# A change to a kernel

A Trainium2 kernel in Tile for eight cores. Each change is traced through the code before it is run; then its result is given, and at the end why.

## The inputs

From the reference program:

~~~python
kernel_name = 'mk_adaln_d1_jaxref_r8_658952'
_drawn_inputs = setup_float32
def setup_float32(seed: int=0):
    np.random.seed(seed)
    _w = jnp.asarray
    def _L0_attn_setup():
        import jax, jax.numpy as jnp
        import numpy as np
        D = 128
        key = jax.random.key(0)
        k0, k1, k2, k3 = jax.random.split(key, 4)
        x = jax.random.normal(k0, (4, 256, D), dtype=jnp.float32)
        Wk = jax.random.normal(k1, (D, D), dtype=jnp.float32) * 0.02
        Wq = jax.random.normal(k2, (D, D), dtype=jnp.float32) * 0.02
        Wv = jax.random.normal(k3, (D, D), dtype=jnp.float32) * 0.02
        return {'x': x, 'Wk': Wk, 'Wq': Wq, 'Wv': Wv}
    _L0_attn_in = _L0_attn_setup()
    def _L0_ffn_setup():
        import jax, jax.numpy as jnp
        import numpy as np
        B, S, H, E, K = (2, 128, 128, 8, 2)
        F = 4 * H
        key = jax.random.key(0)
        ks = jax.random.split(key, 8)
        std = 0.02
        return {'x': jax.random.normal(ks[0], (B, S, H), jnp.float32), 'gate_w': jax.random.normal(ks[1], (E, H), jnp.float32) * (std / np.sqrt(H)), 'gate_bias': jnp.zeros((E,), jnp.float32), 'Wu': jax.random.normal(ks[2], (E, F, H), jnp.float32) * std, 'bu': jnp.zeros((E, F), jnp.float32), 'Wd': jax.random.normal(ks[3], (E, H, F), jnp.float32) * std, 'bd': jnp.zeros((E, H), jnp.float32), 'sWu': jax.random.normal(ks[4], (F, H), jnp.float32) * std, 'sbu': jnp.zeros((F,), jnp.float32), 'sWd': jax.random.normal(ks[5], (H, F), jnp.float32) * std, 'sbd': jnp.zeros((H,), jnp.float32)}
    _L0_ffn_in = _L0_ffn_setup()
    _L0_c = _w((lambda *s: np.random.randn(*s).astype(np.float32) * 0.05)(2, 128))
    _L0_wmod = _w((lambda *s: np.random.randn(*s).astype(np.float32) * 0.05)(128, 6 * 128) * 128 ** (-0.5))
    _d = {'L0_attn_x': _L0_attn_in['x'], 'L0_attn_Wk': _L0_attn_in['Wk'], 'L0_attn_Wq': _L0_attn_in['Wq'], 'L0_attn_Wv': _L0_attn_in['Wv'], 'L0_ffn_gate_w': _L0_ffn_in['gate_w'], 'L0_ffn_gate_bias': _L0_ffn_in['gate_bias'], 'L0_ffn_Wu': _L0_ffn_in['Wu'], 'L0_ffn_bu': _L0_ffn_in['bu'], 'L0_ffn_Wd': _L0_ffn_in['Wd'], 'L0_ffn_bd': _L0_ffn_in['bd'], 'L0_ffn_sWu': _L0_ffn_in['sWu'], 'L0_ffn_sbu': _L0_ffn_in['sbu'], 'L0_ffn_sWd': _L0_ffn_in['sWd'], 'L0_ffn_sbd': _L0_ffn_in['sbd'], 'L0_c': _L0_c, 'L0_wmod': _L0_wmod}
    _x0 = _d['L0_attn_x']
    _d['L0_attn_x'] = jax.random.normal(jax.random.fold_in(jax.random.key(0), 1), (2, 2048, 128), dtype=_x0.dtype)
    del _x0
    return _d
def setup_float32(seed=0):
    import zlib
    import numpy as np
    out = dict(_drawn_inputs(seed))
    spreads = {'L0_ffn_gate_bias': (0.0, 0.352),
     'L0_ffn_bu': (0.0, 0.8),
     'L0_ffn_bd': (0.0, 0.467),
     'L0_ffn_sbu': (0.0, 0.8),
     'L0_ffn_sbd': (0.0, 2.0)}
    factors = {'L0_attn_Wk': 8.0,
     'L0_attn_Wq': 8.0,
     'L0_attn_Wv': 8.0,
     'L0_ffn_gate_w': 5.202,
     'L0_ffn_Wu': 6.016,
     'L0_ffn_Wd': 5.437,
     'L0_ffn_sWu': 8.0,
     'L0_ffn_sWd': 8.0,
     'L0_c': 2.695,
     'L0_wmod': 2.765}
    for name, (base, spread) in spreads.items():
        noise = np.random.default_rng([zlib.crc32(name.encode()), seed]).standard_normal(out[name].shape)
        drawn = base * np.exp(spread * noise) if base else spread * noise
        out[name] = jnp.asarray(drawn.astype(out[name].dtype))
    for name, factor in factors.items():
        out[name] = (out[name] * factor).astype(out[name].dtype)
    return out
def setup_inputs():
    return {k: jnp.asarray(v).astype(jnp.bfloat16) for k, v in setup_float32(0).items()}
~~~

## The kernel

This version passes the check below.

~~~python
import numpy as np
import ml_dtypes
import concourse.bass as bass
from concourse import mybir
from concourse.libnrt import PhysicalAddress, get_dma_mask_from_physical, logical_to_physical_core_id
from contextlib import ExitStack
BF = mybir.dt.bfloat16
F32 = mybir.dt.float32
I32 = mybir.dt.int32
ALU = mybir.AluOpType
ACTF = mybir.ActivationFunctionType
AX = mybir.AxisListType
NEG = -1e30
def input_shard_spec():
    eight = ("core_a", "core_b", "hbm")
    return {
        "L0_attn_x": ("core_a", None, None),
        "L0_c": ("core_a", None),
        "L0_ffn_Wu": (eight, None, None),
        "L0_ffn_Wd": (eight, None, None),
    }
def _mask_table():
    def tok(i):
        return 256 * (i // 2) + 2 * np.arange(128) + (i % 2)
    t = np.zeros((4, 2, 128, 4, 128), np.float32)
    for j in range(4):
        q = 4 * np.arange(128) + j
        for i in range(4):
            bad = tok(i)[:, None] > q[None, :]
            t[j, 0, :, i, :] = np.where(bad, NEG, 0.0)
            t[j, 1, :, i, :] = np.where(bad.T, NEG, 0.0)
    return t.reshape(4, 2, 128, 512).astype(ml_dtypes.bfloat16)
def kernel(tc, ins, outs):
    nc = tc.nc
    x = ins["L0_attn_x"][0]
    out = outs[0]
    G8 = [list(range(8))]
    masks = nc.inline_tensor(_mask_table(), name="mask_table")
    with ExitStack() as es:
        cp = es.enter_context(tc.tile_pool(name="cp", bufs=1))
        wp = es.enter_context(tc.tile_pool(name="wp", bufs=3))
        psA = es.enter_context(tc.psum_pool(name="psA", bufs=3))
        psB = es.enter_context(tc.psum_pool(name="psB", bufs=3))
        psO = es.enter_context(tc.psum_pool(name="psO", bufs=2))
        ET = mybir.EngineType
        ALL = {ET.PE, ET.Activation, ET.DVE, ET.Pool, ET.SP}
        manual = ExitStack()
        manual.enter_context(tc.manual_schedule(engines=ALL))
        ident = cp.tile([128, 128], BF, name="ident")
        nc.gpsimd.memset(ident[:], 0.0)
        nc.gpsimd.affine_select(
            out=ident[:], in_=ident[:], compare_op=ALU.not_equal, fill=1.0, base=0,
            pattern=[[-1, 128]], channel_multiplier=1,
        )
        epsT = cp.tile([128, 1], F32, name="epsT")
        nc.gpsimd.memset(epsT[:], 1e-5)
        identP = cp.tile([128, 128], BF, name="identP")
        nc.gpsimd.tensor_scalar(identP[:], ident[:], -1.0 / 128.0, None, ALU.add)
        cT = cp.tile([128, 1], BF, name="cT")
        xg = [cp.tile([128, 4, 128], BF, name=f"xg{g}") for g in range(4)]
        wmod = cp.tile([128, 768], BF, name="wmod")
        wqkv = cp.tile([128, 3, 128], BF, name="wqkv")
        def load_x(eng, g):
            eng.dma_start(
                out=xg[g][:].rearrange("p (b u) d -> p b u d", u=2),
                in_=x[512 * g : 512 * (g + 1), :].rearrange("(b p u) d -> p b u d", p=128, u=2),
            )
        nc.scalar.preload_act_table_set("natural_log_exp_and_others")
        nc.scalar.dma_start(out=cT[:], in_=ins["L0_c"].rearrange("o d -> d o"))
        nc.scalar.dma_start(out=wmod[:, 0:256], in_=ins["L0_wmod"][:, 0:256])
        nc.scalar.dma_start(out=wqkv[:, 0], in_=ins["L0_attn_Wq"][:, :])
        pid = nc.sync.partition_id()
        jp = pid % 4
        xqb = cp.tile([128, 4, 128], BF, name="xqb")
        nc.sync.dma_start(
            out=xqb[:],
            in_=x[:, :].rearrange("(s p j) d -> j p s d", s=4, j=4)[bass.ds(jp, 1)].rearrange("j p s d -> (j p) s d"),
        )
        nc.sync.dma_start(out=wqkv[:, 1], in_=ins["L0_attn_Wk"][:, :])
        load_x(nc.sync, 0)
        nc.sync.dma_start(out=wmod[:, 256:768], in_=ins["L0_wmod"][:, 256:768])
        load_x(nc.sync, 1)
        mk = cp.tile([128, 512], BF, name="mk")
        nc.sync.dma_start(out=mk[:], in_=masks[bass.ds(jp, 1), 0, :, :].rearrange("o p f -> (o p) f"))
        load_x(nc.sync, 2)
        load_x(nc.sync, 3)
        swun = cp.tile([128, 4, 128], BF, name="swun")
        nc.sync.dma_start(out=swun[:], in_=ins["L0_ffn_sWu"][:, :].rearrange("(n p) d -> p n d", p=128))
        swdn = cp.tile([128, 512], BF, name="swdn")
        nc.sync.dma_start(out=swdn[:], in_=ins["L0_ffn_sWd"][:, :])
        mk7 = cp.tile([128, 7, 512], BF, name="mk7")
        nc.sync.dma_start(out=mk7[:, 3], in_=masks[bass.ds(jp, 1), 1, :, :].rearrange("o p f -> (o p) f"))
        nc.gpsimd.dma_start(out=wqkv[:, 2], in_=ins["L0_attn_Wv"][:, :])
        wun = cp.tile([128, 4, 128], BF, name="wun")
        nc.gpsimd.dma_start(out=wun[:], in_=ins["L0_ffn_Wu"][0].rearrange("(n p) d -> p n d", p=128))
        wdn = cp.tile([128, 512], BF, name="wdn")
        nc.gpsimd.dma_start(out=wdn[:], in_=ins["L0_ffn_Wd"][0])
        misc = cp.tile([44, 128], BF, name="misc")
        nc.gpsimd.dma_start(out=misc[0:32, :], in_=ins["L0_ffn_bu"][:, :].rearrange("e (n p) -> (e n) p", p=128))
        nc.gpsimd.dma_start(out=misc[32:36, :], in_=ins["L0_ffn_sbu"][:].rearrange("(n p) -> n p", p=128))
        nc.gpsimd.dma_start(out=misc[36:44, :], in_=ins["L0_ffn_gate_w"][:, :])
        bd9 = cp.tile([9, 128], BF, name="bd9")
        nc.gpsimd.dma_start(out=bd9[0:8, :], in_=ins["L0_ffn_bd"][:, :])
        nc.gpsimd.dma_start(out=bd9[8:9, :], in_=ins["L0_ffn_sbd"][:].unsqueeze(0))
        gbias = cp.tile([128, 8], BF, name="gbias")
        nc.gpsimd.dma_start(out=gbias[:], in_=ins["L0_ffn_gate_bias"][:].unsqueeze(0).to_broadcast([128, 8]))
        ident32 = cp.tile([128, 128], F32, name="ident32")
        nc.gpsimd.tensor_copy(ident32[:], ident[:])
        wt = cp.tile([128, 4, 9], F32, name="wt")
        nc.gpsimd.memset(wt[:, :, 8:9], 0.1)
        def stats(src, pairs, name):
            t = cp.tile([128, pairs, 6], F32, name=f"st_{name}")
            for b in range(pairs):
                nc.vector.bn_stats(t[:, b], src(b).rearrange("p u d -> p d u"))
            return t
        def rstd(t, pairs, name):
            r = cp.tile([128, pairs, 2], F32, name=f"rs_{name}")
            nc.scalar.activation(r[:], t[:, :, 2::3], ACTF.Ln, scale=1.0 / 128.0, bias=epsT[:])
            nc.scalar.activation(r[:], r[:], ACTF.Exp, scale=-0.5)
            return r
        def normalise(eng, dst, src, st, rs, i):
            b, u = divmod(i, 2)
            eng.tensor_scalar(dst, src, st[:, b, 1 + 3 * u : 2 + 3 * u], rs[:, b, u : u + 1], ALU.subtract, ALU.mult)
        wz = cp.tile([128, 512], BF, name="wz")
        nc.vector.memset(wz[:], 0.0)
        pwarm = [psA.tile([128, 512], F32, name="pwarm", tag="a")]
        def warm(n, w=128):
            for _ in range(n):
                nc.tensor.matmul(pwarm[0][:, 0:w], lhsT=wz[:, 0:128], rhs=wz[:, 0:w], start=True, stop=True)
        xT = [cp.tile([128, 512], BF, name=f"xT{g}") for g in range(4)]
        V = [cp.tile([128, 4, 129], BF, name=f"V{g}") for g in range(4)]
        for g in range(4):
            nc.vector.memset(V[g][:, :, 128:129], 1.0)
        st = [None] * 4
        rs = [None] * 4
        def kstats(g):
            st[g] = stats(lambda b: xg[g][:, 2 * b : 2 * b + 2, :], 2, f"k{g}")
        def tr4(src):
            pz = psB.tile([128, 512], BF, name="pz", tag="b")
            for i in range(4):
                nc.tensor.transpose(pz[:, i * 128 : (i + 1) * 128], src[:, i], ident[:])
            return pz
        def trw(up, dn, pool=psB, tag="b"):
            pt = pool.tile([128, 1024], BF, name="pt", tag=tag)
            for n in range(4):
                nc.tensor.transpose(pt[:, n * 128 : (n + 1) * 128], up[:, n, :], ident[:])
            for n in range(4):
                nc.tensor.transpose(pt[:, 512 + n * 128 : 512 + (n + 1) * 128], dn[:, n * 128 : (n + 1) * 128], ident[:])
            return pt
        ee = cp.tile([128, 3], F32, name="ee")
        warm(7, 512)
        nc.scalar.activation(ee[:, 0:1], cT[:], ACTF.Exp, scale=-1.0)
        nc.vector.tensor_scalar(ee[:, 1:2], ee[:, 0:1], 1.0, None, ALU.add)
        nc.vector.reciprocal(ee[:, 2:3], ee[:, 1:2])
        sc = cp.tile([128, 1], BF, name="sc")
        nc.vector.tensor_tensor(sc[:], ee[:, 2:3], cT[:], ALU.mult)
        sc2 = cp.tile([128, 128], BF, name="sc2")
        nc.vector.tensor_scalar(sc2[:], sc[:].to_broadcast([128, 128]), 2.0, None, ALU.mult)
        pc = psB.tile([128, 8], F32, name="pc", tag="b")
        for n, idx in enumerate((1, 0)):
            nc.tensor.matmul(pc[:, n : n + 1], lhsT=wmod[:, idx * 128 : (idx + 1) * 128], rhs=sc[:], start=True, stop=True)
        mods = cp.tile([128, 4], F32, name="mods")
        nc.vector.tensor_scalar(mods[:, 0:1], pc[:, 0:1], 1.0, None, ALU.add)
        nc.vector.tensor_copy(mods[:, 1:2], pc[:, 1:2])
        stq = stats(lambda b: xqb[:, 2 * b : 2 * b + 2, :], 2, "q")
        warm(3, 512)
        TP = cp.tile([128, 128], BF, name="TP")
        nc.vector.tensor_scalar(TP[:], identP[:], mods[:, 0:1], None, ALU.mult)
        sab = cp.tile([128, 128], BF, name="sab")
        nc.vector.tensor_copy(sab[:], mods[:, 1:2].to_broadcast([128, 128]))
        rsq = rstd(stq, 2, "q")
        pw = psB.tile([128, 512], F32, name="pw", tag="b")
        nc.tensor.matmul(pw[:, 0:128], lhsT=wqkv[:, 0], rhs=TP[:], start=True, stop=True)
        nc.tensor.matmul(pw[:, 128:256], lhsT=wqkv[:, 1], rhs=TP[:], start=True, stop=True)
        nc.tensor.matmul(pw[:, 256:257], lhsT=wqkv[:, 0], rhs=sab[:, 0:1], start=True, stop=True)
        AA = cp.tile([128, 257], BF, name="AA")
        nc.scalar.copy(AA[:], pw[:, 0:257])
        gab = cp.tile([128, 256], F32, name="gab")
        gsg = cp.tile([128, 256], F32, name="gsg")
        ga2 = cp.tile([128, 256], F32, name="ga2")
        pzx0 = psA.tile([128, 512], BF, name="pzx0", tag="a")
        for i in range(4):
            nc.tensor.transpose(pzx0[:, i * 128 : (i + 1) * 128], xg[0][:, i], ident[:])
        pM = psB.tile([128, 132], F32, name="pM", tag="b")
        nc.tensor.matmul(pM[:, 0:128], lhsT=AA[:, 0:128], rhs=AA[:, 128:256], start=True, stop=True)
        nc.tensor.matmul(pM[:, 128:129], lhsT=AA[:, 128:256], rhs=AA[:, 256:257], start=True, stop=True)
        M = cp.tile([128, 128], BF, name="M")
        m0 = cp.tile([128, 1], F32, name="m0")
        zq = cp.tile([128, 4, 128], BF, name="zq")
        for i in range(4):
            r = rsq[:, i // 2, i % 2 : i % 2 + 1]
            nc.vector.tensor_scalar(zq[:, i], xqb[:, i], r, None, ALU.mult)
        nc.scalar.copy(xT[0][:], pzx0[:])
        nc.scalar.mul(M[:], pM[:, 0:128], 1.0 / np.sqrt(128.0))
        nc.scalar.mul(m0[:], pM[:, 128:129], 1.0 / np.sqrt(128.0))
        pzq = []
        for h in range(2):
            pz = psB.tile([128, 256], BF, name="pzq", tag="b")
            for k in range(2):
                nc.tensor.transpose(pz[:, k * 128 : (k + 1) * 128], zq[:, 2 * h + k], ident[:])
            pzq.append(pz)
        ptm = trw(wun, wdn, psO, "o")
        mine = cp.tile([128, 1024], BF, name="mine")
        zqT = cp.tile([128, 512], BF, name="zqT")
        nc.vector.tensor_copy(zqT[:, 0:256], pzq[0][:])
        nc.scalar.copy(zqT[:, 256:512], pzq[1][:])
        kstats(0)
        G = cp.tile([128, 512], BF, name="G")
        pG = [psA.tile([128, 256], F32, name="pG0", tag="a"), psB.tile([128, 256], F32, name="pG1", tag="b")]
        for h in range(2):
            nc.tensor.matmul(pG[h][:], lhsT=M[:], rhs=zqT[:, 256 * h : 256 * (h + 1)], start=True, stop=True)
        nc.vector.tensor_scalar(G[:, 0:256], pG[0][:], m0[:], None, ALU.add)
        nc.scalar.activation(G[:, 256:512], pG[1][:], ACTF.Identity, bias=m0[:])
        pg = psO.tile([128, 264], F32, name="pg", tag="o")
        nc.tensor.matmul(pg[:, 0:128], lhsT=sc2[:], rhs=wmod[:, 256:384], start=True, stop=True)
        nc.tensor.matmul(pg[:, 128:256], lhsT=sc2[:], rhs=wmod[:, 640:768], start=True, stop=True)
        for n, idx in ((256, 3), (257, 4)):
            nc.tensor.matmul(pg[:, n : n + 1], lhsT=wmod[:, idx * 128 : (idx + 1) * 128], rhs=sc[:], start=True, stop=True)
        pwv = psB.tile([128, 256], F32, name="pwv", tag="b")
        nc.tensor.matmul(pwv[:, 0:128], lhsT=TP[:], rhs=wqkv[:, 2], start=True, stop=True)
        nc.tensor.matmul(pwv[:, 128:256], lhsT=sab[:], rhs=wqkv[:, 2], start=True, stop=True)
        warm(1, 512)
        pgs = cp.tile([128, 256], F32, name="pgs")
        nc.vector.tensor_copy(pgs[:], pg[:, 0:256])
        rs[0] = rstd(st[0], 2, "k0")
        mT = cp.tile([128, 44], F32, name="mT")
        nc.vector.scalar_tensor_tensor(ga2[:, 0:128], pgs[:, 0:128], -1.0, pgs[:, 0:128], ALU.mult, ALU.max)
        nc.vector.tensor_scalar(gsg[:, 0:128], pgs[:, 0:128], 0.0, 0.5, ALU.is_ge, ALU.subtract)
        kstats(1)
        nc.vector.scalar_tensor_tensor(gab[:, 0:128], ga2[:, 0:128], 0.5, gsg[:, 0:128], ALU.max, ALU.mult)
        nc.vector.tensor_scalar(mods[:, 3:4], pg[:, 257:258], 1.0, None, ALU.add)
        nc.vector.tensor_copy(mods[:, 2:3], pg[:, 256:257])
        gbB = cp.tile([128, 128], BF, name="gbB")
        WV = cp.tile([128, 128], BF, name="WV")
        nc.vector.tensor_tensor(WV[:], pwv[:, 0:128], gab[:, 0:128], ALU.mult)
        cst = cp.tile([128, 128], F32, name="cst")
        nc.vector.tensor_tensor(cst[:], pwv[:, 128:256], gab[:, 0:128], ALU.mult)
        every = cp.tile([128, 8, 1024], BF, name="every")
        xqc = cp.tile([128, 4, 128], F32, name="xqc")
        def values(g):
            pv_ = psB.tile([128, 4, 128], F32, name="pv_", tag="b")
            for i in range(4):
                nc.tensor.matmul(pv_[:, i], lhsT=xT[g][:, i * 128 : (i + 1) * 128], rhs=WV[:], start=True, stop=True)
            return pv_
        def values_out(g, pv_):
            nc.vector.tensor_tensor(
                V[g][:, :, 0:128], pv_[:], rs[g][:].rearrange("p b u -> p (b u)").unsqueeze(2).to_broadcast([128, 4, 128]), ALU.mult
            )
        poA = psO.tile([128, 3, 129], F32, name="poA", tag="o")
        poB = psO.tile([128, 1, 129], F32, name="poB", tag="o")
        def scores(ps, g, i, W):
            blk = slice(i * 128, (i + 1) * 128)
            if g in (0, 3):
                nc.tensor.matmul(ps[:, 0:128], lhsT=ident[:], rhs=mk[:, blk], start=True, stop=False)
                nc.tensor.matmul(ps[:, 0:128], lhsT=xT[g][:, blk], rhs=G[:, g * 128 : (g + 1) * 128], start=False, stop=True)
                if g == 0:
                    nc.tensor.matmul(ps[:, 128:W], lhsT=xT[g][:, blk], rhs=G[:, 128:512], start=True, stop=True)
            else:
                nc.tensor.matmul(ps[:, 0:W], lhsT=xT[g][:, blk], rhs=G[:, g * 128 : 512], start=True, stop=True)
        def pv(g, i, pT):
            for s in list(range(g + 1, 4)) + [g]:
                po, c = (poA if s < 3 else poB), s % 3
                first = (g, i) == (0, 0) and s in (1, 3)
                last = (g, i, s) in ((2, 3, 2), (3, 3, 3))
                nc.tensor.matmul(
                    po[:, c], lhsT=pT[:, (s - g) * 128 : (s - g + 1) * 128], rhs=V[g][:, i], start=first, stop=last,
                )
        h2T = cp.tile([128, 512], BF, name="h2T")
        h2T32 = cp.tile([128, 512], F32, name="h2T32")
        x2 = cp.tile([128, 4, 128], F32, name="x2")
        lg = cp.tile([128, 4, 8], F32, name="lg")
        rl = cp.tile([128, 4], F32, name="rl")
        bad = cp.tile([128, 4], BF, name="bad")
        good = cp.tile([128, 4], F32, name="good")
        nbad = cp.tile([1, 1], I32, name="nbad")
        onesc = cp.tile([128, 1], BF, name="onesc")
        nc.vector.memset(onesc[:], 1.0)
        def check(po, h):
            sl = slice(3 * h, 3 + h)
            nc.vector.tensor_scalar(good[:, sl], po[:, :, 128], 1e-30, None, ALU.is_ge)
            yield
            nc.vector.scalar_tensor_tensor(good[:, sl], po[:, :, 128], 1e30, good[:, sl], ALU.is_le, ALU.mult)
            yield
        def after(po, h):
            sl = slice(3 * h, 3 + h)
            nc.vector.reciprocal(rl[:, sl], po[:, :, 128])
            yield
            for s in range(3 * h, 3 + h):
                nc.vector.scalar_tensor_tensor(x2[:, s], po[:, s % 3, 0:128], rl[:, s : s + 1], xqc[:, s], ALU.mult, ALU.add)
            sl = slice(2 * h, 2 * h + 2)
            yield
            st2 = stats(lambda b: x2[:, sl, :], 1, f"x2{h}")
            yield
            rs2 = rstd(st2, 1, f"x2{h}")
            if h == 1:
                nc.scalar.preload_act_table_set("gelu_and_others")
            yield
            z2 = cp.tile([128, 2, 128], F32, name=f"zz{h}")
            for k in range(2):
                normalise(nc.vector, z2[:, k], x2[:, 2 * h + k], st2, rs2, k)
                yield
            for k in range(2):
                nc.tensor.transpose(pzz[h][:, 128 * k : 128 * (k + 1)], z2[:, k], ident32[:])
            yield
        def h2_bf16():
            nc.vector.tensor_scalar(h2T[:, 0:256], pzz[0][:], mods[:, 3:4], mods[:, 2:3], ALU.mult, ALU.add)
            nc.scalar.activation(h2T[:, 256:512], pzz[1][:], ACTF.Identity, scale=mods[:, 3:4], bias=mods[:, 2:3])
        def h2_f32(h):
            c = slice(256 * h, 256 * h + 256)
            nc.vector.tensor_scalar(h2T32[:, c], pzz[h][:], mods[:, 3:4], mods[:, 2:3], ALU.mult, ALU.add)
        def gate(h):
            sl = slice(2 * h, 2 * h + 2)
            pl = psB.tile([128, 2, 8], F32, name="pl", tag="b")
            for k in range(2):
                s = 2 * h + k
                nc.tensor.matmul(pl[:, k], lhsT=h2T32[:, 128 * s : 128 * (s + 1)], rhs=mT[:, 36:44], start=True, stop=True)
            nc.vector.tensor_tensor(lg[:, sl], pl[:], gbias[:].unsqueeze(1).to_broadcast([128, 2, 8]), ALU.add)
            for k in range(2):
                nc.vector.max(m8[:, 2 * h + k], lg[:, 2 * h + k])
        m8 = cp.tile([128, 4, 8], F32, name="m8")
        shw = cp.tile([128, 1024], BF, name="shw")
        dum = cp.tile([128, 1], F32, name="dum")
        mk01 = cp.tile([128, 512], BF, name="mk01")
        nc.vector.tensor_scalar(mk01[:], mk[:], -1.0, None, ALU.is_ge)
        full = [cp.tile([128, 8, 128], BF, name=f"full{s}") for s in range(4)]
        units = [(g, i) for g in range(4) for i in range(4)]
        pss = {}
        pts = {}
        def unit_scores(n):
            g, i = units[n]
            pss[n] = psA.tile([128, 512], F32, name="ps", tag="a")
            scores(pss[n], g, i, 128 * (4 - g))
        def unit_exp(n):
            g, i = units[n]
            W = 128 * (4 - g)
            pts[n] = wp.tile([128, 512], BF, name="pT", tag="pT", bufs=8)
            nc.scalar.activation(pts[n][:, 0:W], pss[n][:, 0:W], ACTF.Exp, scale=rs[g][:, i // 2, i % 2 : i % 2 + 1])
            if g in (1, 2):
                (nc.gpsimd if n < 10 else nc.vector).tensor_tensor(pts[n][:, 0:128], pts[n][:, 0:128], mk01[:, i * 128 : (i + 1) * 128], ALU.mult)
        def unit_pv(n):
            pv(*units[n], pts[n])
        def unit(n, *pvs):
            if n < 16:
                unit_scores(n)
                unit_exp(n)
            for m in pvs:
                unit_pv(m)
        def scale_wd(W):
            Wv = W.rearrange("p (n h) -> p n h", h=128)
            nc.gpsimd.tensor_tensor(Wv, Wv, gbB[:].unsqueeze(1).to_broadcast([128, 4, 128]), ALU.mult)
        A = after(poA, 0)
        B = after(poB, 1)
        unit(0)
        pz1 = tr4(xg[1])
        unit(1)
        nc.scalar.copy(mine[:, 0:512], ptm[:, 0:512])
        nc.vector.tensor_copy(xT[1][:], pz1[:])
        unit(2)
        nc.scalar.copy(mine[:, 512:1024], ptm[:, 512:1024])
        gather = ExitStack()
        cc = gather.enter_context(tc.collective(replica_groups=G8, shared_outs=[every[:]], sems=1))
        inc = cc.remote_dma_broadcast_einops(every[:], mine[:], remote_sem=cc.sems[0], repeat="R p f -> S p R f")
        for s in range(4):
            nc.gpsimd.tensor_tensor(xqc[:, s], xqb[:, s], cst[:], ALU.add)
        unit(3)
        rs[1] = rstd(st[1], 2, "k1")
        pv0 = values(0)
        values_out(0, pv0)
        pv1 = values(1)
        unit(4)
        kstats(2)
        values_out(1, pv1)
        pz2_ = tr4(xg[2])
        rs[2] = rstd(st[2], 2, "k2")
        unit(16, 0)
        unit(5, 1, 2)
        nc.vector.tensor_copy(xT[2][:], pz2_[:])
        kstats(3)
        unit(6, 3)
        pv2 = values(2)
        values_out(2, pv2)
        rs[3] = rstd(st[3], 2, "k3")
        unit(7, 4)
        pz3 = tr4(xg[3])
        nc.vector.tensor_copy(xT[3][:], pz3[:])
        unit(8, 5)
        unit(9, 6)
        pm = psB.tile([128, 48], BF, name="pm", tag="b")
        nc.tensor.transpose(pm[:, 0:44], misc[0:44, :], ident[0:44, 0:44])
        nc.vector.tensor_copy(mT[:], pm[:, 0:44])
        pv3 = values(3)
        values_out(3, pv3)
        unit(10, 7)
        unit(11, 8)
        unit(12, 9)
        unit(13, 10, 11)
        CA = check(poA, 0)
        CB = check(poB, 1)
        next(A)
        next(CA)
        next(A)
        next(A)
        unit(14, 12)
        unit(15)
        pts_ = trw(swun, swdn)
        unit(16, 13, 14, 15)
        nc.scalar.copy(shw[:, 0:512], pts_[:, 0:512])
        nc.scalar.mul(shw[:, 512:1024], pts_[:, 512:1024], 0.1)
        next(A)
        next(B)
        next(CB)
        next(B)
        next(CA)
        next(B)
        next(CB)
        next(A)
        nc.vector.tensor_scalar(bad[:], good[:], -1.0, 1.0, ALU.mult, ALU.add)
        next(A)
        pwarm[0] = psA.tile([128, 512], F32, name="pwarm", tag="a")
        warm(7, 512)
        pn = psB.tile([1, 4], F32, name="pn", tag="b")
        nc.tensor.matmul(pn[:], lhsT=onesc[:], rhs=bad[:], start=True, stop=True)
        warm(1, 384)
        pzz = [psB.tile([128, 256], F32, name=f"pzz{h}", tag="b") for h in range(2)]
        next(A)
        next(B)
        next(B)
        nc.vector.tensor_reduce(nbad[:], pn[:], AX.X, ALU.max)
        next(B)
        next(B)
        h2_bf16()
        nc.gpsimd.tensor_scalar(gsg[:, 128:256], pgs[:, 128:256], 0.0, 0.5, ALU.is_ge, ALU.subtract)
        nc.gpsimd.tensor_tensor(ga2[:, 128:256], pgs[:, 128:256], gsg[:, 128:256], ALU.mult)
        nc.gpsimd.tensor_scalar(ga2[:, 128:256], ga2[:, 128:256], 0.25, 2.0, ALU.max, ALU.mult)
        nc.gpsimd.tensor_tensor(gbB[:], ga2[:, 128:256], gsg[:, 128:256], ALU.mult)
        nc.gpsimd.tensor_tensor(bd9[:], bd9[:], gbB[0:9, :], ALU.mult)
        scale_wd(shw[:, 512:1024])
        cc.wait_inc(cc.sems[0], inc, acquire=[every[:]])
        gather.close()
        for e in range(8):
            scale_wd(every[:, e, 512:1024])
        for f in full:
            nc.gpsimd.memset(f[:], 0.0)
        manual.close()
        def slow():
            zfT = []
            for g in range(4):
                zf = wp.tile([128, 4, 128], BF, name="zf", tag="zf")
                for i in range(4):
                    normalise(nc.vector, zf[:, i], xg[g][:, i], st[g], rs[g], i)
                pz = tr4(zf)
                t = cp.tile([128, 512], BF, name=f"zfT{g}")
                nc.vector.tensor_copy(t[:], pz[:])
                zfT.append(t)
            nc.gpsimd.memset(mk7[:, 0:3], 0.0)
            nc.gpsimd.memset(mk7[:, 4:7], NEG)
            mk7f = mk7[:].rearrange("p n k -> p (n k)")
            x2f = x2[:].rearrange("p s d -> p (s d)")
            xqf = xqc[:].rearrange("p s d -> p (s d)")
            z2f = cp.tile([128, 512], F32, name="z2f")
            with tc.For_i(0, 4) as s:
                mx = wp.tile([128, 4], F32, name="mx", tag="mx")
                pss = []
                for g in range(4):
                    ps = psA.tile([128, 512], F32, name="ps", tag="a")
                    nc.tensor.matmul(ps[:], lhsT=G[:, bass.ds(s * 128, 128)], rhs=zfT[g][:], start=True, stop=True)
                    sm_ = wp.tile([128, 512], F32, name="sm_", tag="sm_", bufs=4)
                    nc.vector.tensor_tensor(sm_[:], ps[:], mk7f[:, bass.ds((g + 3) * 512 - s * 512, 512)], ALU.add)
                    nc.vector.reduce_max(mx[:, g : g + 1], sm_[:], AX.X)
                    pss.append(sm_)
                negm = wp.tile([128, 1], F32, name="negm", tag="negm")
                nc.vector.tensor_reduce(negm[:], mx[:], AX.X, ALU.max, negate=True)
                po = psO.tile([128, 129], F32, name="po", tag="o")
                pt = psB.tile([128, 512], BF, name="ptt", tag="b")
                for g in range(4):
                    p = wp.tile([128, 512], BF, name="pT", tag="pT", bufs=8)
                    nc.scalar.activation(p[:], pss[g][:], ACTF.Exp, bias=negm[:])
                    for i in range(4):
                        nc.tensor.transpose(pt[:, i * 128 : (i + 1) * 128], p[:, i * 128 : (i + 1) * 128], ident[:])
                    pT = wp.tile([128, 512], BF, name="pT", tag="pT", bufs=8)
                    nc.vector.tensor_copy(pT[:], pt[:])
                    for i in range(4):
                        nc.tensor.matmul(po[:], lhsT=pT[:, i * 128 : (i + 1) * 128], rhs=V[g][:, i], start=(g == 0 and i == 0), stop=(g == 3 and i == 3))
                r = wp.tile([128, 1], F32, name="r1", tag="r1")
                nc.vector.reciprocal(r[:], po[:, 128:129])
                nc.vector.scalar_tensor_tensor(
                    x2f[:, bass.ds(s * 128, 128)], po[:, 0:128], r[:], xqf[:, bass.ds(s * 128, 128)], ALU.mult, ALU.add
                )
                xs = x2f[:, bass.ds(s * 128, 128)]
                st2 = wp.tile([128, 1, 6], F32, name="sst", tag="sst")
                nc.vector.bn_stats(st2[:, 0], xs.unsqueeze(1).to_broadcast([128, 2, 128]).rearrange("p u d -> p d u"))
                rs2 = rstd(st2, 1, "slow")
                normalise(nc.vector, z2f[:, bass.ds(s * 128, 128)], xs, st2, rs2, 0)
            for s in range(4):
                nc.tensor.transpose(pzz[s // 2][:, 128 * (s % 2) : 128 * (s % 2 + 1)], z2f[:, 128 * s : 128 * (s + 1)], ident32[:])
            h2_bf16()
            nc.scalar.activation(dum[:], h2T[:, 511:512], ACTF.Gelu)
        nb = nc.values_load(nbad[0:1, 0:1], min_val=0, max_val=512, skip_runtime_bounds_check_because="a count of at most 512 queries")
        with tc.If(nb > 0):
            slow()
        manual = ExitStack()
        manual.enter_context(tc.manual_schedule(engines=ALL))
        acc = cp.tile([128, 4, 128], F32, name="acc")
        th = cp.tile([128, 4, 8], F32, name="th")
        sel = cp.tile([128, 4, 8], F32, name="sel")
        sm = cp.tile([128, 4], F32, name="sm")
        wb = cp.tile([128, 4, 9], BF, name="wb")
        wT = cp.tile([9, 512], BF, name="wT")
        def weights():
            nc.vector.tensor_tensor(sel[:], lg[:], m8[:, :, 1:2].to_broadcast([128, 4, 8]), ALU.is_ge)
            nc.vector.scalar_tensor_tensor(th[:], th[:], 1.0, sel[:], ALU.add, ALU.mult)
            nc.vector.tensor_reduce(sm[:], th[:], AX.X, ALU.add)
            nc.vector.tensor_scalar(sm[:], sm[:], 2e-6, None, ALU.add)
            nc.vector.reciprocal(sm[:], sm[:])
            nc.vector.tensor_tensor(wt[:, :, 0:8], th[:], sm[:].unsqueeze(2).to_broadcast([128, 4, 8]), ALU.mult)
            nc.vector.tensor_copy(wb[:], wt[:])
        def W_of(e):
            return shw if e == 8 else every[:, e, :]
        class Piece:
            def __init__(self, e, s0, s1):
                self.e, self.s0, self.s1 = e, s0, s1
            def up(self, k):
                if k == 0:
                    self.a1 = wp.tile([128, 4, 512], BF, name="a1", tag="a1")
                c = slice(128 * self.s0, 128 * self.s1)
                n = 128 * (self.s1 - self.s0)
                pu = psA.tile([128, 512], F32, name="pu", tag="a")
                nc.tensor.matmul(pu[:, 0:n], lhsT=W_of(self.e)[:, k * 128 : (k + 1) * 128], rhs=h2T[:, c], start=True, stop=True)
                nc.scalar.activation(self.a1[:, k, c], pu[:, 0:n], ACTF.Gelu, bias=mT[:, 4 * self.e + k : 4 * self.e + k + 1])
            def down(self, k):
                if k == 0:
                    self.py = psO.tile([128, 4, 128], F32, name="py", tag="o")
                W = W_of(self.e)[:, 512 + k * 128 : 512 + (k + 1) * 128]
                for s in range(self.s0, self.s1):
                    nc.tensor.matmul(
                        self.py[:, s], lhsT=self.a1[:, k, s * 128 : (s + 1) * 128], rhs=W,
                        start=(k == 0 and s == self.s0), stop=(k == 3 and s == self.s1 - 1),
                    )
        def accumulate(p, base, dst=None):
            for s in range(p.s0, p.s1):
                d = acc[:, s] if dst is None else dst(s)
                nc.vector.scalar_tensor_tensor(d, p.py[:, s], wt[:, s, p.e : p.e + 1], base[:, s], ALU.mult, ALU.add)
        def run(pieces, hooks, lag=3):
            q = [(p, k) for p in pieces for k in range(4)]
            for i in range(len(q) + lag):
                if i < len(q):
                    q[i][0].up(q[i][1])
                if i in (2, 4):
                    gate(i // 2 - 1)
                if i >= lag:
                    p, k = q[i - lag]
                    p.down(k)
                    for f in hooks.get((p, k), ()):
                        f()
        full8 = {e: Piece(e, 0, 4) for e in (8, 0, 1, 2, 3, 4, 5, 6)}
        tail = {(e, h): Piece(e, 2 * h, 2 * h + 2) for e in (7,) for h in range(2)}
        res = [cp.tile([128, 128], BF, name=f"res{s}") for s in range(4)]
        def soft():
            nc.scalar.activation(th[:], lg[:], ACTF.Tanh, scale=0.5)
            weights()
        pwt, pbd = [], []
        def wtrans(k):
            if k == 0:
                pwt.append(psB.tile([9, 512], BF, name="pwt", tag="b"))
            nc.tensor.transpose(pwt[0][:, k * 128 : (k + 1) * 128], wb[:, k], ident[:])
            if k == 3:
                nc.vector.tensor_copy(wT[:], pwt[0][:])
        def down_biases(k):
            if k == 0:
                pbd.append(psB.tile([128, 4, 128], F32, name="pbd", tag="b"))
            nc.tensor.matmul(pbd[0][:, k], lhsT=wT[:, k * 128 : (k + 1) * 128], rhs=bd9[:], start=True, stop=True)
            if k == 3:
                nc.vector.tensor_tensor(acc[:], acc[:], pbd[0][:], ALU.add)
        hooks = {(full8[8], 1): [soft]}
        hooks[(full8[8], 3)] = [lambda: nc.vector.tensor_tensor(acc[:], full8[8].py[:], x2[:], ALU.add)]
        hooks[(full8[0], 3)] = [lambda: accumulate(full8[0], acc)]
        hooks[(full8[1], 3)] = [lambda: accumulate(full8[1], acc)]
        for e in range(2, 7):
            hooks[(full8[e], 3)] = [lambda e=e: accumulate(full8[e], acc)]
        for h in range(2):
            hooks[(tail[7, h], 3)] = [
                lambda h=h: accumulate(tail[7, h], acc, lambda s: res[s][:])
            ]
        for k in range(4):
            hooks.setdefault((full8[1], 2), []).append(lambda k=k: wtrans(k))
            hooks.setdefault((full8[3], 2), []).append(lambda k=k: down_biases(k))
        h2_f32(0)
        h2_f32(1)
        run(
            [full8[e] for e in (8, 0, 1, 2, 3, 4, 5, 6)] + [tail[7, 0], tail[7, 1]], hooks
        )
        manual.close()
        with tc.collective(replica_groups=G8, shared_outs=[f[:] for f in full], sems=4) as cc:
            for arm in tc.SwitchCoreId([ET.Pool], n=512):
                rank = arm.logical % 8
                base = arm.logical - rank
                phys = [logical_to_physical_core_id(base + r, arm.node_id_4) for r in range(8)]
                root = PhysicalAddress.from_phys(phys[0], node_id=arm.node_id_4)
                for i in range(4):
                    cc.remote_dma(
                        full[i][:, rank], res[i][:], remote_sem=cc.sems[i], pid=root.pnc, routing_id=root.rid,
                        dma_engine_mask=get_dma_mask_from_physical(phys[rank], phys[0]),
                    )
                if rank == 0:
                    inc = sum(bin(get_dma_mask_from_physical(p, phys[0])).count("1") for p in phys)
                    for i in range(4):
                        cc.wait_inc(cc.sems[i], inc, acquire=[full[i][:]])
        for s in range(4):
            for b in range(2):
                eng = nc.sync if b == 0 else nc.scalar
                eng.dma_start(
                    out=out[b, 512 * s : 512 * (s + 1), :].rearrange("(p j) d -> p j d", j=4),
                    in_=full[s][:, b * 4 : (b + 1) * 4, :],
                )
~~~

## The check

Each version is built for the chip and then run in the instruction-level simulator with its race detector on. The run must end, and the outputs must be finite and agree with the reference within bounds. A version can fail by a data race, a semaphore race, a deadlock, NaN or inf, wrong values, a read of memory that it has not written, or a refusal by the build. The simulator fills memory that was never written with NaN and refuses most reads of bytes that still belong to an earlier tile. Tile gives a tile its slot at its first write; tiles of one tag take their slots in the order in which the code first writes them, while other ready work may be reordered; a deadlock over slots is found when the kernel is built.

## Change 1, to the kernel above

~~~diff
--- before.py
+++ after.py
@@ -18,6 +18,7 @@
         "L0_c": ("core_a", None),
         "L0_ffn_Wu": (eight, None, None),
         "L0_ffn_Wd": (eight, None, None),
+        "L0_ffn_bu": (eight, None),
     }
 def _mask_table():
     def tok(i):
@@ -39,9 +40,10 @@
     with ExitStack() as es:
         cp = es.enter_context(tc.tile_pool(name="cp", bufs=1))
         wp = es.enter_context(tc.tile_pool(name="wp", bufs=3))
-        psA = es.enter_context(tc.psum_pool(name="psA", bufs=3))
-        psB = es.enter_context(tc.psum_pool(name="psB", bufs=3))
+        psB = es.enter_context(tc.psum_pool(name="psB", bufs=2))
         psO = es.enter_context(tc.psum_pool(name="psO", bufs=2))
+        early = ExitStack()
+        psA = early.enter_context(tc.psum_pool(name="psA", bufs=4))
         ET = mybir.EngineType
         ALL = {ET.PE, ET.Activation, ET.DVE, ET.Pool, ET.SP}
         manual = ExitStack()
@@ -95,10 +97,11 @@
         nc.gpsimd.dma_start(out=wun[:], in_=ins["L0_ffn_Wu"][0].rearrange("(n p) d -> p n d", p=128))
         wdn = cp.tile([128, 512], BF, name="wdn")
         nc.gpsimd.dma_start(out=wdn[:], in_=ins["L0_ffn_Wd"][0])
-        misc = cp.tile([44, 128], BF, name="misc")
-        nc.gpsimd.dma_start(out=misc[0:32, :], in_=ins["L0_ffn_bu"][:, :].rearrange("e (n p) -> (e n) p", p=128))
-        nc.gpsimd.dma_start(out=misc[32:36, :], in_=ins["L0_ffn_sbu"][:].rearrange("(n p) -> n p", p=128))
-        nc.gpsimd.dma_start(out=misc[36:44, :], in_=ins["L0_ffn_gate_w"][:, :])
+        brow = cp.tile([1, 512], BF, name="brow")
+        nc.gpsimd.dma_start(out=brow[:], in_=ins["L0_ffn_bu"][:, :])
+        misc = cp.tile([12, 128], BF, name="misc")
+        nc.gpsimd.dma_start(out=misc[0:4, :], in_=ins["L0_ffn_sbu"][:].rearrange("(n p) -> n p", p=128))
+        nc.gpsimd.dma_start(out=misc[4:12, :], in_=ins["L0_ffn_gate_w"][:, :])
         bd9 = cp.tile([9, 128], BF, name="bd9")
         nc.gpsimd.dma_start(out=bd9[0:8, :], in_=ins["L0_ffn_bd"][:, :])
         nc.gpsimd.dma_start(out=bd9[8:9, :], in_=ins["L0_ffn_sbd"][:].unsqueeze(0))
@@ -135,8 +138,8 @@
         rs = [None] * 4
         def kstats(g):
             st[g] = stats(lambda b: xg[g][:, 2 * b : 2 * b + 2, :], 2, f"k{g}")
-        def tr4(src):
-            pz = psB.tile([128, 512], BF, name="pz", tag="b")
+        def tr4(src, pool=psB, tag="b"):
+            pz = pool.tile([128, 512], BF, name="pz", tag=tag)
             for i in range(4):
                 nc.tensor.transpose(pz[:, i * 128 : (i + 1) * 128], src[:, i], ident[:])
             return pz
@@ -181,7 +184,7 @@
         pzx0 = psA.tile([128, 512], BF, name="pzx0", tag="a")
         for i in range(4):
             nc.tensor.transpose(pzx0[:, i * 128 : (i + 1) * 128], xg[0][:, i], ident[:])
-        pM = psB.tile([128, 132], F32, name="pM", tag="b")
+        pM = psA.tile([128, 132], F32, name="pM", tag="a")
         nc.tensor.matmul(pM[:, 0:128], lhsT=AA[:, 0:128], rhs=AA[:, 128:256], start=True, stop=True)
         nc.tensor.matmul(pM[:, 128:129], lhsT=AA[:, 128:256], rhs=AA[:, 256:257], start=True, stop=True)
         M = cp.tile([128, 128], BF, name="M")
@@ -206,7 +209,7 @@
         nc.scalar.copy(zqT[:, 256:512], pzq[1][:])
         kstats(0)
         G = cp.tile([128, 512], BF, name="G")
-        pG = [psA.tile([128, 256], F32, name="pG0", tag="a"), psB.tile([128, 256], F32, name="pG1", tag="b")]
+        pG = [psA.tile([128, 256], F32, name="pG0", tag="a"), psA.tile([128, 256], F32, name="pG1", tag="a")]
         for h in range(2):
             nc.tensor.matmul(pG[h][:], lhsT=M[:], rhs=zqT[:, 256 * h : 256 * (h + 1)], start=True, stop=True)
         nc.vector.tensor_scalar(G[:, 0:256], pG[0][:], m0[:], None, ALU.add)
@@ -223,7 +226,7 @@
         pgs = cp.tile([128, 256], F32, name="pgs")
         nc.vector.tensor_copy(pgs[:], pg[:, 0:256])
         rs[0] = rstd(st[0], 2, "k0")
-        mT = cp.tile([128, 44], F32, name="mT")
+        mT = cp.tile([128, 12], F32, name="mT")
         nc.vector.scalar_tensor_tensor(ga2[:, 0:128], pgs[:, 0:128], -1.0, pgs[:, 0:128], ALU.mult, ALU.max)
         nc.vector.tensor_scalar(gsg[:, 0:128], pgs[:, 0:128], 0.0, 0.5, ALU.is_ge, ALU.subtract)
         kstats(1)
@@ -313,7 +316,7 @@
             pl = psB.tile([128, 2, 8], F32, name="pl", tag="b")
             for k in range(2):
                 s = 2 * h + k
-                nc.tensor.matmul(pl[:, k], lhsT=h2T32[:, 128 * s : 128 * (s + 1)], rhs=mT[:, 36:44], start=True, stop=True)
+                nc.tensor.matmul(pl[:, k], lhsT=h2T32[:, 128 * s : 128 * (s + 1)], rhs=mT[:, 4:12], start=True, stop=True)
             nc.vector.tensor_tensor(lg[:, sl], pl[:], gbias[:].unsqueeze(1).to_broadcast([128, 2, 8]), ALU.add)
             for k in range(2):
                 nc.vector.max(m8[:, 2 * h + k], lg[:, 2 * h + k])
@@ -348,18 +351,22 @@
         def scale_wd(W):
             Wv = W.rearrange("p (n h) -> p n h", h=128)
             nc.gpsimd.tensor_tensor(Wv, Wv, gbB[:].unsqueeze(1).to_broadcast([128, 4, 128]), ALU.mult)
+        wraw = cp.tile([128, 512], BF, name="wraw")
+        sb128 = cp.tile([128, 1], F32, name="sb128")
+        TU = cp.tile([128, 128], BF, name="TU")
+        on128 = cp.tile([1, 128], BF, name="on128")
+        nc.vector.memset(on128[:], 1.0 / 128.0)
         A = after(poA, 0)
         B = after(poB, 1)
         unit(0)
         pz1 = tr4(xg[1])
         unit(1)
-        nc.scalar.copy(mine[:, 0:512], ptm[:, 0:512])
+        nc.scalar.copy(wraw[:], ptm[:, 0:512])
         nc.vector.tensor_copy(xT[1][:], pz1[:])
+        nc.vector.tensor_scalar(sb128[:], mods[:, 2:3], 1.0 / 128.0, None, ALU.mult)
+        nc.vector.tensor_scalar(TU[:], identP[:], mods[:, 3:4], sb128[:], ALU.mult, ALU.add)
         unit(2)
         nc.scalar.copy(mine[:, 512:1024], ptm[:, 512:1024])
-        gather = ExitStack()
-        cc = gather.enter_context(tc.collective(replica_groups=G8, shared_outs=[every[:]], sems=1))
-        inc = cc.remote_dma_broadcast_einops(every[:], mine[:], remote_sem=cc.sems[0], repeat="R p f -> S p R f")
         for s in range(4):
             nc.gpsimd.tensor_tensor(xqc[:, s], xqb[:, s], cst[:], ALU.add)
         unit(3)
@@ -368,14 +375,21 @@
         values_out(0, pv0)
         pv1 = values(1)
         unit(4)
+        pmn = psA.tile([128, 512], F32, name="pmn", tag="a")
+        nc.tensor.matmul(pmn[:], lhsT=TU[:], rhs=wraw[:], start=True, stop=False)
+        nc.tensor.matmul(pmn[:], lhsT=on128[:], rhs=brow[:], start=False, stop=True)
         kstats(2)
         values_out(1, pv1)
+        nc.vector.tensor_copy(mine[:, 0:512], pmn[:])
         pz2_ = tr4(xg[2])
         rs[2] = rstd(st[2], 2, "k2")
         unit(16, 0)
         unit(5, 1, 2)
         nc.vector.tensor_copy(xT[2][:], pz2_[:])
         kstats(3)
+        gather = ExitStack()
+        cc = gather.enter_context(tc.collective(replica_groups=G8, shared_outs=[every[:]], sems=1))
+        inc = cc.remote_dma_broadcast_einops(every[:], mine[:], remote_sem=cc.sems[0], repeat="R p f -> S p R f")
         unit(6, 3)
         pv2 = values(2)
         values_out(2, pv2)
@@ -386,8 +400,8 @@
         unit(8, 5)
         unit(9, 6)
         pm = psB.tile([128, 48], BF, name="pm", tag="b")
-        nc.tensor.transpose(pm[:, 0:44], misc[0:44, :], ident[0:44, 0:44])
-        nc.vector.tensor_copy(mT[:], pm[:, 0:44])
+        nc.tensor.transpose(pm[:, 0:12], misc[:], ident[0:12, 0:12])
+        nc.vector.tensor_copy(mT[:], pm[:, 0:12])
         pv3 = values(3)
         values_out(3, pv3)
         unit(10, 7)
@@ -418,7 +432,7 @@
         next(A)
         pwarm[0] = psA.tile([128, 512], F32, name="pwarm", tag="a")
         warm(7, 512)
-        pn = psB.tile([1, 4], F32, name="pn", tag="b")
+        pn = psA.tile([1, 4], F32, name="pn", tag="a")
         nc.tensor.matmul(pn[:], lhsT=onesc[:], rhs=bad[:], start=True, stop=True)
         warm(1, 384)
         pzz = [psB.tile([128, 256], F32, name=f"pzz{h}", tag="b") for h in range(2)]
@@ -448,7 +462,7 @@
                 zf = wp.tile([128, 4, 128], BF, name="zf", tag="zf")
                 for i in range(4):
                     normalise(nc.vector, zf[:, i], xg[g][:, i], st[g], rs[g], i)
-                pz = tr4(zf)
+                pz = tr4(zf, psO, "o")
                 t = cp.tile([128, 512], BF, name=f"zfT{g}")
                 nc.vector.tensor_copy(t[:], pz[:])
                 zfT.append(t)
@@ -471,7 +485,7 @@
                 negm = wp.tile([128, 1], F32, name="negm", tag="negm")
                 nc.vector.tensor_reduce(negm[:], mx[:], AX.X, ALU.max, negate=True)
                 po = psO.tile([128, 129], F32, name="po", tag="o")
-                pt = psB.tile([128, 512], BF, name="ptt", tag="b")
+                pt = psO.tile([128, 512], BF, name="ptt", tag="o")
                 for g in range(4):
                     p = wp.tile([128, 512], BF, name="pT", tag="pT", bufs=8)
                     nc.scalar.activation(p[:], pss[g][:], ACTF.Exp, bias=negm[:])
@@ -500,6 +514,9 @@
             slow()
         manual = ExitStack()
         manual.enter_context(tc.manual_schedule(engines=ALL))
+        early.close()
+        psF = es.enter_context(tc.psum_pool(name="psF", bufs=2))
+        hp = cp.tile([128, 512], BF, name="hp")
         acc = cp.tile([128, 4, 128], F32, name="acc")
         th = cp.tile([128, 4, 8], F32, name="th")
         sel = cp.tile([128, 4, 8], F32, name="sel")
@@ -519,14 +536,24 @@
         class Piece:
             def __init__(self, e, s0, s1):
                 self.e, self.s0, self.s1 = e, s0, s1
-            def up(self, k):
-                if k == 0:
+            def up(self, j):
+                if j == 0:
                     self.a1 = wp.tile([128, 4, 512], BF, name="a1", tag="a1")
                 c = slice(128 * self.s0, 128 * self.s1)
                 n = 128 * (self.s1 - self.s0)
-                pu = psA.tile([128, 512], F32, name="pu", tag="a")
-                nc.tensor.matmul(pu[:, 0:n], lhsT=W_of(self.e)[:, k * 128 : (k + 1) * 128], rhs=h2T[:, c], start=True, stop=True)
-                nc.scalar.activation(self.a1[:, k, c], pu[:, 0:n], ACTF.Gelu, bias=mT[:, 4 * self.e + k : 4 * self.e + k + 1])
+                pu = psF.tile([128, 2, 512], F32, name="pu", tag="f")
+                for k in (2 * j, 2 * j + 1):
+                    nc.tensor.matmul(
+                        pu[:, k % 2, 0:n], lhsT=W_of(self.e)[:, k * 128 : (k + 1) * 128], rhs=(h2T if self.e == 8 else hp)[:, c],
+                        start=True, stop=True,
+                    )
+                    if self.e == 8:
+                        nc.scalar.activation(self.a1[:, k, c], pu[:, k % 2, 0:n], ACTF.Gelu, bias=mT[:, k : k + 1])
+                if self.e != 8:
+                    nc.scalar.activation(self.a1[:, 2 * j : 2 * j + 2, c], pu[:, :, 0:n], ACTF.Gelu)
+            def downs(self, j):
+                for k in (2 * j, 2 * j + 1):
+                    self.down(k)
             def down(self, k):
                 if k == 0:
                     self.py = psO.tile([128, 4, 128], F32, name="py", tag="o")
@@ -540,17 +567,17 @@
             for s in range(p.s0, p.s1):
                 d = acc[:, s] if dst is None else dst(s)
                 nc.vector.scalar_tensor_tensor(d, p.py[:, s], wt[:, s, p.e : p.e + 1], base[:, s], ALU.mult, ALU.add)
-        def run(pieces, hooks, lag=3):
-            q = [(p, k) for p in pieces for k in range(4)]
+        def run(pieces, hooks, lag=2):
+            q = [(p, j) for p in pieces for j in range(2)]
             for i in range(len(q) + lag):
                 if i < len(q):
                     q[i][0].up(q[i][1])
-                if i in (2, 4):
-                    gate(i // 2 - 1)
+                if i in (1, 2):
+                    gate(i - 1)
                 if i >= lag:
-                    p, k = q[i - lag]
-                    p.down(k)
-                    for f in hooks.get((p, k), ()):
+                    p, j = q[i - lag]
+                    p.downs(j)
+                    for f in hooks.get((p, j), ()):
                         f()
         full8 = {e: Piece(e, 0, 4) for e in (8, 0, 1, 2, 3, 4, 5, 6)}
         tail = {(e, h): Piece(e, 2 * h, 2 * h + 2) for e in (7,) for h in range(2)}
@@ -571,21 +598,22 @@
             nc.tensor.matmul(pbd[0][:, k], lhsT=wT[:, k * 128 : (k + 1) * 128], rhs=bd9[:], start=True, stop=True)
             if k == 3:
                 nc.vector.tensor_tensor(acc[:], acc[:], pbd[0][:], ALU.add)
-        hooks = {(full8[8], 1): [soft]}
-        hooks[(full8[8], 3)] = [lambda: nc.vector.tensor_tensor(acc[:], full8[8].py[:], x2[:], ALU.add)]
-        hooks[(full8[0], 3)] = [lambda: accumulate(full8[0], acc)]
-        hooks[(full8[1], 3)] = [lambda: accumulate(full8[1], acc)]
+        hooks = {(full8[8], 0): [soft]}
+        hooks[(full8[8], 1)] = [lambda: nc.vector.tensor_tensor(acc[:], full8[8].py[:], x2[:], ALU.add)]
+        hooks[(full8[0], 1)] = [lambda: accumulate(full8[0], acc)]
+        hooks[(full8[1], 1)] = [lambda: accumulate(full8[1], acc)]
         for e in range(2, 7):
-            hooks[(full8[e], 3)] = [lambda e=e: accumulate(full8[e], acc)]
+            hooks[(full8[e], 1)] = [lambda e=e: accumulate(full8[e], acc)]
         for h in range(2):
-            hooks[(tail[7, h], 3)] = [
+            hooks[(tail[7, h], 1)] = [
                 lambda h=h: accumulate(tail[7, h], acc, lambda s: res[s][:])
             ]
         for k in range(4):
-            hooks.setdefault((full8[1], 2), []).append(lambda k=k: wtrans(k))
-            hooks.setdefault((full8[3], 2), []).append(lambda k=k: down_biases(k))
-        h2_f32(0)
-        h2_f32(1)
+            hooks.setdefault((full8[1], 0), []).append(lambda k=k: wtrans(k))
+            hooks.setdefault((full8[3], 0), []).append(lambda k=k: down_biases(k))
+        for h in range(2):
+            h2_f32(h)
+            nc.vector.tensor_scalar(hp[:, 256 * h : 256 * h + 256], pzz[h][:], 1.0, None, ALU.add)
         run(
             [full8[e] for e in (8, 0, 1, 2, 3, 4, 5, 6)] + [tail[7, 0], tail[7, 1]], hooks
         )
~~~

### Trace

1. Hunks in order.
 - `L0_ffn_bu` becomes sharded eight ways.
 - psB drops from 3 to 2 slots; psA rises to 4 and moves to an `early` stack opened last.
 - `brow` [1,512] takes bu; `misc` shrinks to 12 rows.
 - `tr4` gains a pool argument.
 - pM, pG1 and pn move to tag "a".
 - mT has 12 columns; the gate reads 4:12.
 - `wraw`, `sb128`, `TU`, `on128` and `pmn` are new; `mine[:, 0:512]` now comes from pmn, and the gather starts later.
 - Slow-path pz and ptt move to tag "o".
 - psA closes after the If; psF has two [128,2,512] F32 slots.
 - `hp` is added; `up`/`downs` work on k pairs; lag is 2; hook keys are renumbered.

2. PSUM space. Early: psB 2 + psO 2 + psA 4 = 8 banks. Late: one `pu` is 2*512*4 = 4096 bytes, so 2 banks, and two slots make 4; 2+2+4 = 8. The pool closed is the one opened last, so psF can take its range. It fits exactly.

3. Does pG1 wait on a tile that cannot be released? Tag "a" is first written as pwarm, pzx0, pM, pG0, pG1. pwarm is written again by `warm(1, 512)`, later on PE than pG1. With strict slot rotation pG1 would need pwarm's slot and PE would block itself. The passing code shows which rule holds: its slow path writes four `pz` tiles in psB (3 slots) while pzz0 and pzz1 stay live until `h2_bf16`. Rotation would have stalled there, so any free slot serves. pzx0 is freed by `nc.scalar.copy(xT[0][:], pzx0[:])`, which precedes pG1 and depends only on the transposes. pG1 takes that slot.

4. Tag "b" with 2 slots, by first write: pc, pw, pzq0, pzq1, pwv, pz1, pv0, pv1, pz2_, pv2, pz3, pm, pv3, pts_, pzz0, pzz1, pl, pl, pwt, pbd.
 - pzq1 needs pw, freed by the AA copy.
 - pwv needs pzq0, freed by the zqT copy.
 - pv0 needs pwv, freed by WV and cst.
 - pv1 needs pz1, whose copy to xT[1] precedes it.
 - pz2_ follows `values_out(0, pv0)`; pv2 follows `values_out(1, pv1)`.
 - pzz0 needs pv3; pzz1 needs pts_, freed by the two shw writes.
 - The first pl comes at i=1, after both h2_f32 and both hp writes, the last reads of pzz.
 No tile waits on a later reader.

5. psO in the slow path: poA and poB have had their last reads in `check` and `after`. Four pz pass through in turn, then po and ptt are live together, two tiles in two slots. Both finish inside the iteration. Closed.

6. pmn in psA: units 0 to 4 precede it and their tiles are freed by their exps. Its reader on DVE, `tensor_copy(mine[:, 0:512], pmn[:])`, stands behind kstats(2) and `values_out(1, pv1)`, which needs only pv1, already issued on PE. There is no cycle. The matmul pair accumulates K=128, then K=1, over one full [128,512] bank; the first has start=True, the second start=False. Both begin at partition 0, and the Trainium skill's TensorE page says matmuls start and end in program order, so the second adds to landed sums.

7. Who writes the new operands? wraw: ACT from ptm, before pmn. mods[:, 2:4]: DVE, after kstats(1), before sb128 and TU on the same engine. identP: Pool, near the start. on128: DVE memset. brow: DMA of the local [1,512] shard. All have writers before their readers, and Tile supplies the waits. The two [P,1] scalars of TU are both F32.

8. Is the folding right? TU[k,m] = (I − 1/128)·a[k] + b[k]/128, where a is mods 3 and b is mods 2. Then mine[m,f] = a[m]W[m,f] − mean(aW) + (b·W + bu)/128. The expert's operand is hp = z+1. Against z, which sums to zero, the constants vanish and a·W·z remains. Against ones, the first two terms cancel and the rest gives b·W + bu. That equals W·(a z + b) + bu, so Gelu without bias is right. bf16 errors: 127/128 and 1/128 are exact in identP, and rounding TU by about 2^-9 over 128 terms of W near 0.12 gives some 0.002, against bu of spread 0.8. Not a danger.

9. Does each expert get its own bu? Its spec uses the same `eight` tuple as Wu and Wd, so row e stays with expert e. Shared expert 8 keeps h2T and `mT[:, k : k + 1]`; misc rows 0:4 are sbu. Gate rows 4:12 match `mT[:, 4:12]`. The transpose of 12 rows writes an even, dense count. Consistent.

10. The gather now follows kstats(3). `mine` has two writers, ACT for columns 512 to 1024 and DVE for 0 to 512, both in program order before the broadcast. `cc.wait_inc` and `gather.close()` are unmoved, and `every` is first scaled after them. No wait was dropped.

11. run by hand. q has 20 entries.
 - i=0: up(8,0). i=1: up(8,1), gate(0).
 - i=2: up(0,0), gate(1), downs(8,0), soft; lg is complete.
 - i=3: downs(8,1) sets acc. i=5: accumulate expert 0.
 - i=6: downs(1,0), wtrans 0..3; wb came from soft.
 - i=10: downs(3,0), down_biases; wT exists.
 - i=21: the last tail piece writes res[2], res[3].
 downs(j) reads a1 k = 2j and 2j+1, written by up(j) two trips earlier. At most two or three a1 tiles live in 3 slots. pu at i needs pu at i−2, freed by its Gelu. py of a piece needs the one two back, freed by its accumulate.

12. Gelu over `pu[:, :, 0:n]`: 2 by 512, or 2 by 256 for the tail. Is a two-bank read legal? The Trainium skill's advanced-details page says trn2 can read several PSUM banks in one instruction. Each matmul stays in one bank with start=True. Output a1[:, 2j:2j+2, c] has the same shape.

13. hp is written after the If from pzz, so the slow path's rewrite of pzz is seen. Experts read hp first at i=2. SBUF growth is about 4 KiB on a pool far from full.

14. Weighing. No step leaves a fault. The riskiest new access is pG1's slot while pwarm is still live, closed by the free-slot rule that the old slow path needs and by the `xT[0]` copy freeing pzx0. Next is psF over psA's banks, where the last psA accesses precede the close. The forecast is a pass.

Verdict before the run: it passes the check (chance of passing: 82 in 100).

### Result

The version passed the check.

## Why change 1 passed

A near version deadlocked:

~~~text
concourse.bass_interp.DeadlockException: Deadlock detected!
Tile pz_621 (needed by I-622, InstMatmult from kernel.py::144) is waiting for a slot of tag 'b' of pool 'psB' (bufs=2); all of that tag's slots are held by pzz0_572, pzz1_573.
Tile zf_652 (needed by I-653, InstTensorScalarPtr from kernel.py::126) is waiting for a slot of tag 'zf' (without tag= or offset=, a tile's tag is its name) of pool 'wp' (bufs=3); all of that tag's slots are held by zf_616, zf_628, zf_640.
If the tiles on a line above must be live at the same time, raise bufs= for their tag or give some of them another tag.
[cut]
~~~

From that version to this one:

~~~diff
--- before.py
+++ after.py
@@ -139,6 +139,6 @@
         def kstats(g):
             st[g] = stats(lambda b: xg[g][:, 2 * b : 2 * b + 2, :], 2, f"k{g}")
-        def tr4(src):
-            pz = psB.tile([128, 512], BF, name="pz", tag="b")
+        def tr4(src, pool=psB, tag="b"):
+            pz = pool.tile([128, 512], BF, name="pz", tag=tag)
             for i in range(4):
                 nc.tensor.transpose(pz[:, i * 128 : (i + 1) * 128], src[:, i], ident[:])
@@ -463,5 +463,5 @@
                 for i in range(4):
                     normalise(nc.vector, zf[:, i], xg[g][:, i], st[g], rs[g], i)
-                pz = tr4(zf)
+                pz = tr4(zf, psO, "o")
                 t = cp.tile([128, 512], BF, name=f"zfT{g}")
                 nc.vector.tensor_copy(t[:], pz[:])
~~~

The slow path inside `with tc.If(nb > 0):` is where it could most easily have broken. psB falls from 3 slots to 2, and `pzz = [psB.tile(...) for h in range(2)]` takes both. They cannot be released there: `slow()` writes them again, `h2_bf16` reads them, and after the If `h2_f32` and the `hp` writes read them. The kernel before the change had a third slot in psB for the path's `pz` and `ptt`.

Here `pz = tr4(zf, psO, "o")` and `pt = psO.tile(...)` use psO, whose two slots are free because poA and poB have had their last reads. Each `pz` ends at the copy to its `zfT`; then `po` and `ptt` fill two slots.

The near version differs only in `tr4` and in its call in `slow()`. Its message says `pz_621` waits for tag 'b' of psB, held by `pzz0_572, pzz1_573`. The line on `zf_652` is likely the consequence: the first transposes never ran, so zf_616, zf_628 and zf_640 stayed held.

The rule, from the message: a tile waits while all slots of its tag are held by tiles still to be used. The check says that such a deadlock is found when the kernel is built, so the arm counts whether or not it runs.

The trace in hindsight. The forecast was right. Step 5 decided it: four `pz`, then `po` and `ptt`, in a free psO. Step 4 listed tag "b" for the main path but did not say that pzz0 and pzz1 fill psB throughout `slow()`, and step 14 ranked pG1 above this place.

False: step 3, "stay live until `h2_bf16`". They live on to `h2_f32` after the If, and here to the `hp` writes, as steps 4 and 13 themselves have it. Step 3's inference about free slots survives. Also false: step 6, "which needs only pv1". `values_out(1, pv1)` reads `rs[1]` too, which ACT writes by the `rstd` that stands before `values(0)`; there is still no cycle.

Recounts agree: 2+2+4 banks, 20 queue entries, i=21 last. The pass settles the pG1 slot, the psF reuse and the two-bank Gelu for the build and simulator; a chip was not run.

To carry over. When a change lowers `bufs` of a PSUM tag, count the tiles live across each conditional block and check that every tile first written inside it still has a slot, even if the block is rarely taken.
